# A change to a kernel

A Trainium2 kernel in raw Bass for eight cores. Each change is traced through the code before it is run; then its result is given, and at the end why.

## The inputs

From the reference program:

~~~python
kernel_name = 'mk_seq_postln_d1_jaxref_4096_18357c'
def setup_inputs(seed: int = 0):
    np.random.seed(seed)
    _w = jnp.asarray
    def _L0_attn_setup():
        import jax, jax.numpy as jnp
        import numpy as np
        NUM_HEADS = 32
        NUM_KV_HEADS = 8
        HEAD_DIM = 128
        HIDDEN = 4096
        BLOCK_SIZE = 16
        NUM_BLOCKS = 512
        BLOCKS_PER_REQ = 256
        B, S = (1, 2048)
        ROPE_BASE = 10000.0
        def _rope_cos_sin(seq_len, dim, dtype):
            inv_freq = 1.0 / ROPE_BASE ** (jnp.arange(0, dim, 2, dtype=jnp.float32) / dim)
            t = jnp.arange(seq_len, dtype=jnp.float32)
            freqs = jnp.outer(t, inv_freq)
            emb = jnp.concatenate([freqs, freqs], -1)
            return (jnp.cos(emb).astype(dtype), jnp.sin(emb).astype(dtype))
        def _rotate_half(x):
            d = x.shape[-1] // 2
            return jnp.concatenate([-x[..., d:], x[..., :d]], axis=-1)
        key = jax.random.key(seed)
        ks = jax.random.split(key, 6)
        sc = 0.02
        return {'hidden_states': jax.random.normal(ks[0], (B, S, HIDDEN), jnp.float32), 'k_cache': jax.random.normal(ks[1], (NUM_BLOCKS, NUM_KV_HEADS, BLOCK_SIZE, HEAD_DIM), jnp.float32), 'v_cache': jax.random.normal(ks[2], (NUM_BLOCKS, NUM_KV_HEADS, BLOCK_SIZE, HEAD_DIM), jnp.float32), 'Wq': jax.random.normal(ks[3], (HIDDEN, HIDDEN), jnp.float32) * sc, 'Wo': jax.random.normal(ks[4], (HIDDEN, HIDDEN), jnp.float32) * sc, 'block_table': jax.random.randint(ks[5], (BLOCKS_PER_REQ,), 0, NUM_BLOCKS, jnp.int32)}
    _L0_attn_in = _L0_attn_setup()
    def _L0_ffn_setup():
        import jax, jax.numpy as jnp
        import numpy as np
        UNITS = 4096
        INPUT_SIZE = 4096
        COMPRESSED = INPUT_SIZE * UNITS // 8
        key = jax.random.key(seed)
        k1, k2 = jax.random.split(key)
        x = jax.random.normal(k1, (2, 4096, INPUT_SIZE), dtype=jnp.float32)
        kernel = jax.random.randint(k2, (COMPRESSED,), -1, 2, dtype=jnp.int32).astype(jnp.int8)
        return {'x': x, 'kernel': kernel}
    _L0_ffn_in = _L0_ffn_setup()
    _d = {
        "L0_attn_hidden_states": _L0_attn_in["hidden_states"],
        "L0_attn_k_cache": _L0_attn_in["k_cache"],
        "L0_attn_v_cache": _L0_attn_in["v_cache"],
        "L0_attn_Wq": _L0_attn_in["Wq"],
        "L0_attn_Wo": _L0_attn_in["Wo"],
        "L0_attn_block_table": _L0_attn_in["block_table"],
        "L0_ffn_kernel": _L0_ffn_in["kernel"],
    }
    _x0 = _d["L0_attn_hidden_states"]
    _d["L0_attn_hidden_states"] = jax.random.normal(jax.random.fold_in(jax.random.key(seed), 1), (4, 4096, 4096), dtype=_x0.dtype)
    del _x0
    return _d
~~~

## The kernel

This version passes the check below.

~~~python
import contextlib
import numpy as np
import ml_dtypes
import concourse.bass as bass
import concourse.mybir as mybir
from concourse.bass import IndirectOffsetOnAxis
from concourse.bass_utils import run_bass_kernel_spmd
F32 = mybir.dt.float32
BF16 = mybir.dt.bfloat16
I32 = mybir.dt.int32
I8 = mybir.dt.int8
AF = mybir.ActivationFunctionType
ALU = mybir.AluOpType
NCORES = 8
T = 2048
D = 4096
NH = 32
HD = 128
NKV = 8
NBLK, BS, NSEL = 512, 16, 256
HT = T // 2
NSTEP = 16
NU = 32
UNITS = NSTEP * 4 * NU
NROW = T // 128
NOB = 16
SCALE = float(np.float32(1.0) / np.float32(np.sqrt(np.float32(128.0))))
CSHIFT = 10.0
EPS = 1e-5
SEQ = 4096
_NC_CACHE = None
def _host_tables(core):
    inv_freq = (np.float32(1.0) /
                np.power(np.float32(10000.0),
                         np.arange(0, HD, 2, dtype=np.float32) / np.float32(HD)))
    t = np.arange(SEQ, dtype=np.float32)
    freqs = np.outer(t, inv_freq).astype(np.float32)
    emb = np.concatenate([freqs, freqs], -1)
    cos = np.cos(emb).astype(np.float32)
    sin = np.sin(emb).astype(np.float32)
    off = (core % 2) * T
    cosT = np.ascontiguousarray(cos[off:off + T].T)
    sinT = np.ascontiguousarray(sin[off:off + T].T)
    sinT[64:] = -sinT[64:]
    return cosT.astype(ml_dtypes.bfloat16), sinT.astype(ml_dtypes.bfloat16)
def _staged_order():
    pro = ([("x", i) for i in range(4)] + [("wq", 0)] + [("x", i) for i in range(4, 8)]
           + [("k", 0), ("wq", 1), ("wq", 2)])
    heads = [[] for _ in range(64)]
    heads[0] = [("wq", 3), ("wq", 4)]
    heads[1] = [("k", 1), ("wq", 5)]
    heads[2] = [("wq", 6), ("wq", 7)]
    heads[3] = [("wq", 8), ("wq", 9)]
    for hd in range(4, 27):
        if hd % 4 == 1:
            heads[hd].append(("k", hd // 4 + 1))
            continue
        if hd % 4 == 2:
            heads[hd].append(("wq", hd + 5))
        if hd + 6 < 32:
            heads[hd].append(("wq", hd + 6))
    heads[28] = [("x", 8), ("x", 9)]
    heads[29] = [("x", 10), ("x", 11), ("x", 12)]
    heads[30] = [("x", 13), ("x", 14), ("x", 15), ("k", 8)]
    for hd in range(32, 64):
        heads[hd].append(("wo", hd - 32))
        if hd % 4 == 1 and hd // 4 + 1 < NSTEP:
            heads[hd].append(("k", hd // 4 + 1))
    return pro, heads
PRO, HEADS = _staged_order()
ITEM = {it: k for k, it in enumerate(PRO + [it for one in HEADS for it in one])}
STAGED = {}
_seen = [0, 0]
for _it, _k in ITEM.items():
    _seen[_k % 2] += 32 if _it[0] == "k" else 16
    STAGED[_it] = _seen[_k % 2]
TURNED = PRO[:10]
def _moved(it):
    k = ITEM[it]
    return 16 * (k // 2 + 1 - len(TURNED) // 2)
def _turned(k):
    return ("v_t", "a_t")[k % 2], k // 2 + 1
def _proj(u):
    if u >= 0 and u % NU == 1:
        u += 1
    if u < NU:
        return 64 + 6 * max(0, u - 15)
    if u < 992:
        return min(2048, 96 + 2 * (u + 1) + min(96, max(0, u - 31)))
    if u < 1024:
        return 2048 + 3 * (u - 991)
    return min(4096, 2144 + 2 * (u - 1023))
ROTATE = {}
for _u in range(UNITS):
    for _t in range(_proj(_u - 1) // 32, _proj(_u) // 32):
        ROTATE.setdefault(_u + 1, []).append(_t)
NV = 16
def _added(u):
    hd, j = divmod(u, NU)
    return NV * hd + max(1, j // 2)
def _sum_bank(hd, half):
    if hd == 63:
        return 7 - half
    return 7 - (_proj((hd + 1) * NU + (9, 11)[half] - 1) // 32) % 2
START = (0, 0, 2, 4, 16, 18, 22, 24, 32, 34, 38, 40, 48, 50, 54, 56)
NPOS = START[-1] + NOB
TILES = [(q, row) for q in range(NPOS) for row in range(NROW) if START[row] <= q < START[row] + NOB]
LAST = [TILES.index((START[row] + NOB - 1, row)) for row in range(NROW)]
PASSED = [0]
for _q in range(NPOS):
    PASSED.append(PASSED[-1] + sum(q == _q for q, _ in TILES))
BEHIND = {"first": 0, "fold": 2, "ffn0": 6, "add0": 7, "ffn1": 8, "add1": 9, "second": 11}
STAGES = {}
_at = -6
for _row in range(NROW):
    _at = max(LAST[_row], _at + 6)
    for _name, _d in BEHIND.items():
        STAGES.setdefault(_at + _d, []).append((_name, _row))
NTILE = max(STAGES) + 1
MOMENTS = {}
for _w in range(NTILE):
    for _name, _row in STAGES.get(_w, ()):
        if _name in ("first", "add1"):
            MOMENTS[_name, _row] = len(MOMENTS) + 1
def _quarter(m, k):
    kind, i = TURNED[k // 4]
    c = k % 4 * 8
    if kind == "x":
        return m.xT.rearrange("p (c t) -> p c t", t=HT)[:, c:c + 8, i * 128:(i + 1) * 128]
    to = m.wqT[0] if kind == "wq" else m.K[0]
    return to.rearrange("p (c o) -> p c o", o=128)[:, c:c + 8, :]
class _Mem:
    pass
SEMS = (
    "d_const", "d_id", "d_stg0", "d_stg1", "d_tr0", "d_tr1", "d_v0", "d_v1", "d_cs",
    "d_wst0", "d_wst1", "d_wl0", "d_wl1", "d_wos", "d_wb0", "d_wb1", "d_cx0", "d_cx1",
    "d_ct0", "d_ct1", "d_ct2", "d_ct3", "d_ct4", "d_z0", "d_z1", "d_z2", "d_z3", "d_z4", "d_z5",
    "d_xs", "d_y0", "d_y1", "d_y2", "d_y3", "d_y4", "d_y5", "d_fk",
    "d_r0", "d_r1", "d_r2", "d_r3",
    "p_t", "p_a", "p_s", "p_ctx", "p_sum", "p_w", "p_f",
    "a_t", "a_e", "a_cx", "a_sr", "a_std",
    "v_idx", "v_t", "v_ro", "v_q", "v_acc", "v_rec", "v_cx", "v_w", "v_l", "v_mv", "v_fold", "v_f",
    "v_y",
)
def sync_program(e, m):
    def slot(it):
        return m.stg[ITEM[it] % 2]
    def transpose(it, out):
        e.wait_ge(m.d_stg[ITEM[it] % 2], STAGED[it])
        e.dma_start(out=out, in_=slot(it), transpose=True).then_inc(m.d_tr[ITEM[it] % 2], 16)
    def x_block(i):
        if i == 8:
            e.wait_ge(m.p_a, 64)
        o = (i % 8) * 128
        transpose(("x", i), m.xT.rearrange("p (c t) -> p c t", t=HT)[:, :, o:o + 128])
    def wq_block(n):
        if n >= 2:
            e.wait_ge(m.p_a, 2 * n - 2)
            e.wait_ge(m.d_wst[n % 2], 16 * min(n // 2, 16))
        if n < 32:
            transpose(("wq", n), m.wqT[n % 2].rearrange("p (c o) -> p c o", o=128))
        else:
            e.dma_start(out=m.wqT[n % 2], in_=m.wqTs[n - 32, :, :]).then_inc(m.d_wl[n % 2], 16)
    def wq_store(n):
        if n:
            e.wait_ge(m.d_tr[ITEM["wq", n] % 2], _moved(("wq", n)))
        e.dma_start(out=m.wqTs[n, :, :], in_=m.wqT[n % 2]).then_inc(m.d_wst[n % 2], 16)
    def k_block(s):
        if s >= 2:
            e.wait_ge(m.p_s, 128 * (s - 1))
        transpose(("k", s), m.K[s % 2].rearrange("p (c q) -> p c q", q=128))
    def wo_block(i):
        if i:
            e.wait_ge(m.d_wos, 16 * i)
        transpose(("wo", i), m.wor.rearrange("p (c o) -> p c o", o=128))
    def wo_store(i):
        e.wait_ge(m.d_tr[ITEM["wo", i] % 2], _moved(("wo", i)))
        e.dma_start(out=m.woTs[i, :, :], in_=m.wor).then_inc(m.d_wos, 16)
    def cx_store(hd):
        s, h = divmod(hd, 4)
        head = (s % 8) * 4 + h
        t0 = (s // 8) * HT
        e.wait_ge(m.v_cx, hd + 1)
        e.dma_start(out=m.ctx_s[head, :, t0:t0 + HT], in_=m.ctxn[hd % 2]
                    ).then_inc(m.d_cx[hd % 2], 16)
    def tables(half):
        if half:
            e.wait_ge(m.v_ro, 64)
        t0 = half * HT
        e.dma_start(out=m.cos, in_=m.cos_in[:, t0:t0 + HT]).then_inc(m.d_cs, 16)
        e.dma_start(out=m.sin, in_=m.sin_in[:, t0:t0 + HT]).then_inc(m.d_cs, 16)
    def wo_load(q):
        if q < 2:
            e.wait_ge(m.p_a, 128)
        else:
            e.wait_ge(m.p_w, PASSED[q - 1])
        if q < NOB:
            e.wait_ge(m.d_wos, 16 * (2 * q + 2))
        b = q % NOB
        for h in range(2):
            e.dma_start(out=m.woT[q % 2][:, h * 4096:(h + 1) * 4096],
                        in_=m.woTs[2 * b + h, :, :]).then_inc(m.d_wb[q % 2], 16)
    def cx_load(row):
        if row == 4:
            e.wait_ge(m.p_s, UNITS)
        elif row > 4:
            e.wait_ge(m.p_w, LAST[row - 5] + 1)
        for k in range(2):
            e.wait_ge(m.d_cx[k], 16 * (16 if row < 8 else 32))
        e.dma_start(out=m.ctxT[row % 5].rearrange("p (h t) -> p h t", t=128),
                    in_=m.ctx_s[:, :, row * 128:(row + 1) * 128].rearrange("h d t -> d h t")
                    ).then_inc(m.d_ct[row % 5], 16)
    e.dma_start(out=m.ident, in_=m.ident_c).then_inc(m.d_id, 16)
    e.dma_start(out=m.idx[:, :], in_=m.bt_in.rearrange("(b p) -> p b", p=128),
                allow_slow_non_contiguous=True).then_inc(m.d_const, 16)
    e.dma_start(out=m.ones[:, :], in_=m.ones_c).then_inc(m.d_const, 16)
    e.dma_start(out=m.konst[:, :], in_=m.konst_c).then_inc(m.d_const, 16)
    tables(0)
    wq_block(1)
    e.wait_ge(m.a_t, 2 * 5)
    e.wait_ge(m.v_t, 2 * 5)
    wq_store(0)
    wq_block(2)
    wq_store(1)
    wq_store(2)
    for hd in range(64):
        if hd < 28 and hd != 2:
            n = hd + 3 if hd == 0 else hd + 3 if hd == 1 else hd + 4
            wq_block(n)
            wq_store(n)
        if hd == 2:
            wq_block(5)
            wq_store(5)
        if hd in (28, 29):
            wq_block(hd + 4)
        if hd == 32:
            wq_block(34)
        if hd == 29:
            for i in range(8, 11):
                x_block(i)
            tables(1)
        if hd == 30:
            x_block(12)
            x_block(13)
        if hd:
            cx_store(hd - 1)
        if hd == 2:
            wq_block(6)
            wq_store(6)
        if hd == 29:
            x_block(11)
        if hd == 30:
            x_block(14)
            x_block(15)
        if 32 <= hd < 61:
            wq_block(hd + 3)
        if hd == 30:
            k_block(8)
        elif hd % 4 == 1 and hd // 4 + 1 < NSTEP and hd != 29:
            k_block(hd // 4 + 1)
        if hd >= 32:
            if hd > 32:
                wo_store(hd - 33)
            wo_block(hd - 32)
        if hd == 62:
            wo_load(0)
            wo_load(1)
            for row in range(4):
                cx_load(row)
    wo_store(31)
    wo_load(2)
    wo_load(3)
    cx_store(63)
    cx_load(4)
    for q in range(2, NPOS):
        if q + 2 < NPOS:
            wo_load(q + 2)
        for row in range(NROW - 5):
            if START[row] + NOB == q + 1:
                cx_load(row + 5)
def gpsimd_program(e, m):
    def stage(it):
        k = ITEM[it]
        kind, i = it
        if k >= 12:
            e.wait_ge(m.d_tr[k % 2], 16 * (k // 2 - 5))
        elif k >= 2:
            e.wait_ge(m.p_t, 4 * (k - 1))
        if kind != "k":
            src = {"x": m.x_in, "wq": m.wq_in, "wo": m.wo_in}[kind]
            e.dma_start(out=m.stg[k % 2], in_=src[i * 128:(i + 1) * 128, :]
                        ).then_inc(m.d_stg[k % 2], 16)
            return
        hk = i % NKV
        if i == 0:
            e.wait_ge(m.v_idx, 16)
        for b in range(2):
            e.indirect_dma_start(m.stg[k % 2][:, b * 2048:(b + 1) * 2048], None,
                                 m.kc_in.rearrange("b h r d -> (b h) (r d)"),
                                 IndirectOffsetOnAxis(m.idxh[:, b * 8 + hk:b * 8 + hk + 1], 0)
                                 ).then_inc(m.d_stg[k % 2], 16)
        if i >= 2:
            e.wait_ge(m.p_ctx, 128 * (i - 1))
        for b in range(2):
            e.indirect_dma_start(m.V[i % 2][:, b * 2048:(b + 1) * 2048], None,
                                 m.vc_in.rearrange("b h r d -> (b h) (r d)"),
                                 IndirectOffsetOnAxis(m.idxh[:, b * 8 + hk:b * 8 + hk + 1], 0)
                                 ).then_inc(m.d_v[i % 2], 16)
    def x_load(row):
        e.dma_start(out=m.z[row % 6], in_=m.x_in[row * 128:(row + 1) * 128, :]
                    ).then_inc(m.d_z[row % 6], 16)
    def fw_load(c):
        e.dma_start(out=m.fw[c], in_=m.fk_in[c * 128:(c + 1) * 128, :]).then_inc(m.d_fk, 16)
    def y_store(row):
        e.wait_ge(m.v_y, row + 1)
        e.dma_start(out=m.y_out[row * 128:(row + 1) * 128, :], in_=m.z[row % 6]
                    ).then_inc(m.d_y[row % 6], 16)
    e.wait_ge(m.d_id, 16)
    for it in PRO:
        stage(it)
    for one in HEADS:
        for it in one:
            stage(it)
    e.wait_ge(m.p_a, 128)
    x_load(0)
    for k in range(2):
        e.wait_ge(m.d_tr[k], 16 * ((len(ITEM) + 1 - k) // 2 - 5))
    x_load(1)
    e.wait_ge(m.p_ctx, UNITS)
    e.wait_ge(m.v_acc, NV * 64)
    x_load(2)
    e.wait_ge(m.p_sum, 128)
    x_load(3)
    e.wait_ge(m.d_wos, 16 * 32)
    for c in range(4):
        e.wait_ge(m.p_w, 8 + 4 * c)
        fw_load(c)
    e.wait_ge(m.v_cx, 64)
    for k in range(2):
        e.wait_ge(m.d_cx[k], 16 * 32)
    for row in (4, 5):
        e.wait_ge(m.p_w, 8 * row - 8)
        x_load(row)
    for row in range(NROW):
        y_store(row)
        if row + 6 < NROW:
            e.wait_ge(m.d_y[row % 6], 16 * (row // 6 + 1))
            x_load(row + 6)
    for k in range(6):
        e.wait_ge(m.d_y[k], 16 * ((NROW + 5 - k) // 6))
def tensor_program(e, m):
    PA = m.PA
    in_bank = {6: None, 7: None}
    sums_in = {6: 0, 7: 0}
    sums = 0
    def bank(b, n=512):
        return PA[:, b * 512:b * 512 + n]
    def turn(i):
        if i == 0:
            e.wait_ge(m.d_id, 16)
        it = TURNED[i]
        e.wait_ge(m.d_stg[i % 2], STAGED[it])
        for k in range(4 * i, 4 * i + 4):
            if k >= 3:
                taker, count = _turned(k - 3)
                if taker == "v_t":
                    e.wait_ge(m.v_t, count)
                else:
                    e.wait_ge(m.a_t, count)
            for c in range(8):
                o = (k % 4) * 1024 + c * 128
                p = (k % 3) * 1024 + c * 128
                mm = e.matmul(PA[:, p:p + 128], m.stg[i % 2][:, o:o + 128], m.ident,
                              start=True, stop=True)
            mm.then_inc(m.p_t, 1)
    def project(k):
        a, c = divmod(k, 32)
        n, tt = divmod(a, 2)
        b = 6 + a % 2
        if c == 0:
            if tt == 0:
                if n == 0:
                    e.wait_ge(m.v_t, 10)
                    e.wait_ge(m.a_t, 10)
                elif n < 32:
                    e.wait_ge(m.d_tr[ITEM["wq", n] % 2], _moved(("wq", n)))
                else:
                    e.wait_ge(m.d_wl[n % 2], 16 * ((n - 32) // 2 + 1))
            if a == 1:
                e.wait_ge(m.v_t, 18)
                e.wait_ge(m.a_t, 18)
            if n == 32:
                x0 = n // 4 + tt * 4
                for x in range(x0, x0 + 4):
                    e.wait_ge(m.d_tr[ITEM["x", x] % 2], _moved(("x", x)))
            if a >= 2:
                e.wait_ge(m.v_ro, a - 1)
            if sums_in[b]:
                e.wait_ge(m.a_sr, sums_in[b])
            in_bank[b] = a
        mm = e.matmul(bank(b), m.wqT[n % 2][:, c * 128:(c + 1) * 128],
                      m.xT[:, c * HT + tt * 512:c * HT + tt * 512 + 512],
                      start=(c == 0), stop=(c == 31))
        if c == 31:
            mm.then_inc(m.p_a, 1)
    def scores(u):
        s = u // 128
        hd, j = divmod(u, NU)
        if u % 128 == 0:
            if s:
                e.wait_ge(m.d_tr[ITEM["k", s] % 2], _moved(("k", s)))
            else:
                e.wait_ge(m.v_t, 20)
                e.wait_ge(m.a_t, 20)
        if j == 0:
            e.wait_ge(m.v_q, 2 * hd + 2)
        if u >= 2:
            e.wait_ge(m.a_e, u - 1)
        kc = m.K[s % 2][:, j * 128:(j + 1) * 128]
        b = (u % 2) * 2
        q = m.qT[:, (hd % 4) * HT:(hd % 4 + 1) * HT]
        e.matmul(bank(b), kc, q[:, 0:512], start=True, stop=True)
        e.matmul(bank(b + 1), kc, q[:, 512:HT], start=True, stop=True
                 ).then_inc(m.p_s, 1)
    def context(u):
        s = u // 128
        hd, j = divmod(u, NU)
        if u % 128 == 0:
            e.wait_ge(m.d_v[s % 2], 32 * (s // 2 + 1))
        e.wait_ge(m.a_e, u + 1)
        if j == 0 and hd:
            e.wait_ge(m.a_cx, hd)
        vc = m.V[s % 2][:, j * 128:(j + 1) * 128]
        E = m.E[u % 14]
        e.matmul(bank(4), vc, E[:, 0:512], start=(j == 0), stop=(j == 31))
        e.matmul(bank(5), vc, E[:, 512:1024], start=(j == 0), stop=(j == 31)
                 ).then_inc(m.p_ctx, 1)
    def head_sums(hd, half):
        nonlocal sums
        b = _sum_bank(hd, half)
        e.wait_ge(m.v_acc, NV * (hd + 1))
        if in_bank[b] is not None:
            e.wait_ge(m.v_ro, in_bank[b] + 1)
        if sums_in[b]:
            e.wait_ge(m.a_sr, sums_in[b])
        sums += 1
        sums_in[b] = sums
        o = half * 512
        e.matmul(bank(b)[0:1, :], m.ones[:, 0:1], m.acc[:, o:o + 512], start=True, stop=True
                 ).then_inc(m.p_sum, 1)
    def out_tile(w):
        q, row = TILES[w]
        if w == 0:
            e.wait_ge(m.a_e, UNITS)
        if w == PASSED[q]:
            e.wait_ge(m.d_wb[q % 2], 32 * (q // 2 + 1))
        if q == START[row]:
            e.wait_ge(m.d_ct[row % 5], 16 * (row // 5 + 1))
        if w >= 4:
            e.wait_ge(m.v_w, w - 3)
        wo = m.woT[q % 2].rearrange("p (h c o) -> p c h o", h=2, o=128)
        for c in range(NH):
            mm = e.matmul(bank(w % 4, 256), m.ctxT[row % 5][:, c * 128:(c + 1) * 128],
                          wo[:, c, :, :], start=(c == 0), stop=(c == NH - 1))
        mm.then_inc(m.p_w, 1)
    def ffn(row, half):
        if half == 0:
            e.wait_ge(m.d_xs, 16 * (row + 1))
            if row == 0:
                e.wait_ge(m.d_fk, 64)
                e.wait_ge(m.a_cx, 64)
                e.wait_ge(m.a_sr, 128)
        if row or half:
            e.wait_ge(m.v_f, 2 * row + half)
        for ic in range(4):
            for nn in range(4):
                o = half * 2048 + nn * 512
                mm = e.matmul(bank(4 + nn), m.xsT[:, ic * 128:(ic + 1) * 128],
                              m.fw[ic][:, o:o + 512], start=(ic == 0), stop=(ic == 3))
        mm.then_inc(m.p_f, 1)
    for i, it in enumerate(TURNED):
        turn(i)
        if it == ("wq", 0):
            for k in range(32):
                project(k)
        elif it == ("x", 7):
            for k in range(32, 64):
                project(k)
    scores(0)
    for u in range(UNITS):
        hd, j = divmod(u, NU)
        if u + 1 < UNITS:
            scores(u + 1)
        if j == 0 and hd:
            context(u - 1)
        elif j == 2:
            context(u - 2)
            context(u - 1)
        elif j >= 3:
            context(u - 1)
        if hd and j in (9, 11):
            head_sums(hd - 1, j // 11)
        for k in range(_proj(u - 1), _proj(u)):
            project(k)
    context(UNITS - 1)
    head_sums(63, 0)
    head_sums(63, 1)
    for w in range(NTILE):
        if w < len(TILES):
            out_tile(w)
        for name, row in STAGES.get(w, ()):
            if name == "ffn0":
                ffn(row, 0)
            elif name == "ffn1":
                ffn(row, 1)
def scalar_program(e, m):
    PA = m.PA
    def evacuate(hd):
        e.wait_ge(m.p_ctx, NU * (hd + 1))
        if hd:
            e.wait_ge(m.v_cx, hd)
        e.copy(m.cxf, PA[:, 2048:3072]).then_inc(m.a_cx, 1)
    def sums_row(hd, half):
        b = _sum_bank(hd, half)
        e.wait_ge(m.p_sum, 2 * hd + half + 1)
        if hd:
            e.wait_ge(m.v_cx, hd)
        e.copy(m.rcp[0:1, half * 512:(half + 1) * 512], PA[0:1, b * 512:b * 512 + 512]
               ).then_inc(m.a_sr, 1)
    def row_out(hd):
        e.wait_ge(m.a_sr, 2 * hd + 2)
        e.dma_start(out=m.sum_s[hd % 2:hd % 2 + 1, :], in_=m.rcp[0:1, :]).then_inc(m.d_r0, 16)
    def row_in(hd):
        e.wait_ge(m.d_r0, 16 * (hd + 1))
        e.dma_start(out=m.scol[:, :], in_=m.sum_s[hd % 2, :].rearrange("(p i) -> p i", i=8)
                    ).then_inc(m.d_r1, 16)
    def inverse_out(hd):
        e.wait_ge(m.v_rec, hd + 1)
        e.dma_start(out=m.inv_s[hd % 2, :].rearrange("(p i) -> p i", i=8), in_=m.rcol[:, :]
                    ).then_inc(m.d_r2, 16)
    def inverse_in(hd):
        e.wait_ge(m.d_r2, 16 * (hd + 1))
        e.dma_start(out=m.rcp, in_=m.inv_s[hd % 2, :].partition_broadcast(128)
                    ).then_inc(m.d_r3, 16)
    def xs_transpose(row):
        e.wait_ge(m.v_fold, row + 1)
        if row:
            e.wait_ge(m.p_f, 2 * row)
        e.dma_start(out=m.xsT.rearrange("p (c t) -> p c t", t=128), in_=m.xsb, transpose=True
                    ).then_inc(m.d_xs, 16)
    def deviation(k, row):
        mv = m.mv[row % 2]
        e.wait_ge(m.v_mv, k)
        e.activation(mv[:, 2:3], mv[:, 1:2], AF.Sqrt, m.konst[:, 1:2], 1.0).then_inc(m.a_std, 1)
    for k in range(1, 4 * len(TURNED), 2):
        p = (k % 3) * 1024
        e.wait_ge(m.p_t, k + 1)
        e.copy(_quarter(m, k), PA[:, p:p + 1024].rearrange("p (c o) -> p c o", o=128)
               ).then_inc(m.a_t, 1)
    e.wait_ge(m.d_const, 48)
    for u in range(UNITS):
        hd, j = divmod(u, NU)
        e.wait_ge(m.p_s, u + 1)
        if u >= 14:
            e.wait_ge(m.p_ctx, u - 13)
            e.wait_ge(m.v_acc, _added(u - 14))
        b = (u % 2) * 1024
        e.activation(m.E[u % 14], PA[:, b:b + 1024], AF.Exp, m.konst[:, 0:1], SCALE
                     ).then_inc(m.a_e, 1)
        if not hd:
            continue
        if j == 1:
            evacuate(hd - 1)
        if j in (11, 14):
            sums_row(hd - 1, j // 14)
        if j == 15:
            row_out(hd - 1)
        if j == 17:
            row_in(hd - 1)
        if j == 22:
            inverse_out(hd - 1)
        if j == 25:
            inverse_in(hd - 1)
    evacuate(63)
    sums_row(63, 0)
    sums_row(63, 1)
    row_out(63)
    row_in(63)
    inverse_out(63)
    inverse_in(63)
    for (name, row), k in MOMENTS.items():
        deviation(k, row)
        if name == "first":
            xs_transpose(row)
def vector_program(e, m):
    PA = m.PA
    steps = 0
    def rotate(a):
        b = 6 + a % 2
        t0 = (a % 2) * 512
        ps = PA[:, b * 512:b * 512 + 512]
        e.wait_ge(m.d_cs, 32 * (a // 64 + 1))
        e.wait_ge(m.p_a, a + 1)
        if a:
            e.wait_ge(m.v_q, a)
        e.tensor_mul(m.t1[0:64, :], ps[64:128, :], m.sin[64:128, t0:t0 + 512])
        e.tensor_mul(m.t1[64:128, :], ps[0:64, :], m.sin[0:64, t0:t0 + 512])
        e.tensor_mul(m.t2, ps, m.cos[:, t0:t0 + 512]).then_inc(m.v_ro, 1)
        n = a // 2
        o = (n % 4) * HT + t0
        if n >= 4 and t0 == 0:
            e.wait_ge(m.p_s, NU * (n - 3))
        e.wait_ge(m.v_ro, a + 1)
        e.tensor_add(m.qT[:, o:o + 512], m.t1, m.t2).then_inc(m.v_q, 1)
    def add_pair(hd, g):
        E = m.E2[(hd * 16 + g) % 7]
        e.wait_ge(m.a_e, hd * NU + 2 * g + 2)
        if g == 1:
            if hd:
                e.wait_ge(m.v_acc, NV * hd)
            e.tensor_add(m.acc2, m.E2[(hd * 16) % 7], E).then_inc(m.v_acc, 1)
        else:
            e.wait_ge(m.v_acc, NV * hd + g - 1)
            e.tensor_add(m.acc2, m.acc2, E).then_inc(m.v_acc, 1)
    def halves(hd):
        if hd:
            e.wait_ge(m.p_sum, 2 * hd)
        e.wait_ge(m.v_acc, NV * hd + NV - 1)
        e.tensor_add(m.acc, m.acc2[:, 0:1024], m.acc2[:, 1024:2048]).then_inc(m.v_acc, 1)
    def normalize(hd):
        e.wait_ge(m.a_cx, hd + 1)
        e.wait_ge(m.d_r3, 16 * (hd + 1))
        if hd >= 2:
            e.wait_ge(m.d_cx[hd % 2], 16 * (hd // 2))
        e.tensor_mul(m.ctxn[hd % 2], m.cxf, m.rcp).then_inc(m.v_cx, 1)
    def invert(hd):
        e.wait_ge(m.d_r1, 16 * (hd + 1))
        if hd:
            e.wait_ge(m.d_r2, 16 * hd)
        e.reciprocal(m.rcol[:, :], m.scol[:, :]).then_inc(m.v_rec, 1)
    def step():
        nonlocal steps
        steps += 1
        return steps
    def out_tile(w):
        q, row = TILES[w]
        z = m.z[row % 6][:, q % NOB * 256:(q % NOB + 1) * 256]
        e.wait_ge(m.p_w, w + 1)
        if q == START[row]:
            e.wait_ge(m.d_z[row % 6], 16 * (row // 6 + 1))
        e.tensor_add(z, PA[:, (w % 4) * 512:(w % 4) * 512 + 256], z).then_inc(m.v_w, 1)
    def moments(row, c0, c1):
        z, bn = m.z[row % 6], m.bn[row % 2]
        for c in range(c0, c1):
            e.bn_stats(bn[:, 6 * c:6 * c + 6], z[:, c * 512:(c + 1) * 512]).then_inc(m.v_l, 1)
            step()
    def together(row):
        e.wait_ge(m.v_l, steps)
        e.bn_aggr(m.mv[row % 2][:, 0:2], m.bn[row % 2][:, :]).then_inc(m.v_mv, 1)
    def scale_row(row, name, sem):
        mv, z = m.mv[row % 2], m.z[row % 6]
        e.wait_ge(m.a_std, MOMENTS[name, row])
        e.reciprocal(mv[:, 3:4], mv[:, 2:3]).then_inc(m.v_l, 1)
        e.wait_ge(m.v_l, step())
        e.tensor_scalar(z, z, mv[:, 0:1], mv[:, 3:4], op0=ALU.subtract, op1=ALU.mult
                        ).then_inc(sem, 1)
    def fold(row):
        z = m.z[row % 6]
        scale_row(row, "first", m.v_l)
        e.wait_ge(m.v_l, step())
        e.tensor_add(m.f1, z[:, 0:1024], z[:, 1024:2048]).then_inc(m.v_l, 1)
        for o in (2048, 3072):
            e.wait_ge(m.v_l, step())
            e.tensor_add(m.f1, m.f1, z[:, o:o + 1024]).then_inc(m.v_l, 1)
        e.wait_ge(m.v_l, step())
        if row:
            e.wait_ge(m.d_xs, 16 * row)
        e.tensor_add(m.xsb, m.f1[:, 0:512], m.f1[:, 512:1024]).then_inc(m.v_fold, 1)
    def add_ffn(row, half):
        zh = m.z[row % 6][:, half * 2048:(half + 1) * 2048]
        e.wait_ge(m.p_f, 2 * row + half + 1)
        e.tensor_add(zh, PA[:, 2048:4096], zh).then_inc(m.v_f, 1)
        e.wait_ge(m.v_f, 2 * row + half + 1)
        moments(row, 4 * half, 4 * half + 4)
    e.wait_ge(m.d_const, 48)
    for b in range(2):
        for hk in range(NKV):
            e.tensor_scalar(m.idxh[:, b * 8 + hk:b * 8 + hk + 1], m.idx[:, b:b + 1], 8, hk,
                            op0=ALU.mult, op1=ALU.add).then_inc(m.v_idx, 1)
    for k in range(0, 4 * len(TURNED), 2):
        p = (k % 3) * 1024
        e.wait_ge(m.p_t, k + 1)
        e.tensor_copy(_quarter(m, k), PA[:, p:p + 1024].rearrange("p (c o) -> p c o", o=128)
                      ).then_inc(m.v_t, 1)
        if k == 22:
            rotate(0)
        if k == 38:
            rotate(1)
    for u in range(UNITS):
        hd, j = divmod(u, NU)
        if j % 2 and j >= 3:
            add_pair(hd, j // 2)
        if j == 31:
            halves(hd)
        for a in ROTATE.get(u, ()):
            rotate(a)
        if hd and j == 18:
            invert(hd - 1)
        if hd and j == 27:
            normalize(hd - 1)
    invert(63)
    normalize(63)
    for w in range(NTILE):
        if w < len(TILES):
            out_tile(w)
        for name, row in STAGES.get(w, ()):
            if name == "first":
                e.wait_ge(m.v_w, LAST[row] + 1)
                moments(row, 0, 8)
                together(row)
            elif name == "fold":
                fold(row)
            elif name == "add0":
                add_ffn(row, 0)
            elif name == "add1":
                add_ffn(row, 1)
                together(row)
            elif name == "second":
                scale_row(row, "add1", m.v_y)
def build_nc():
    nc = bass.Bass("TRN2", target_bir_lowering=False)
    m = _Mem()
    def dram(name, shape, dtype, kind="Internal"):
        return nc.dram_tensor(name, shape, dtype, kind=kind).ap()
    m.x_in = dram("x_in", [T, D], F32, "ExternalInput")
    m.wq_in = dram("wq_in", [D, D], F32, "ExternalInput")
    m.wo_in = dram("wo_in", [D, D], F32, "ExternalInput")
    m.kc_in = dram("kc_in", [NBLK, NKV, BS, HD], F32, "ExternalInput")
    m.vc_in = dram("vc_in", [NBLK, NKV, BS, HD], F32, "ExternalInput")
    m.bt_in = dram("bt_in", [NSEL], I32, "ExternalInput")
    m.fk_in = dram("fk_in", [512, D], I8, "ExternalInput")
    m.cos_in = dram("cos_in", [HD, T], BF16, "ExternalInput")
    m.sin_in = dram("sin_in", [HD, T], BF16, "ExternalInput")
    m.y_out = dram("y_out", [T, D], F32, "ExternalOutput")
    m.wqTs = dram("wqT_s", [32, 128, 4096], BF16)
    m.woTs = dram("woT_s", [32, 128, 4096], BF16)
    m.ctx_s = dram("ctx_s", [NH, HD, T], BF16)
    m.sum_s = dram("sum_s", [2, HT], F32)
    m.inv_s = dram("inv_s", [2, HT], F32)
    m.ones_c = nc.inline_tensor(np.ones((128, 1), dtype=np.float32), name="ones_c").ap()
    m.ident_c = nc.inline_tensor(np.eye(128, dtype=np.float32).astype(ml_dtypes.bfloat16),
                                 name="ident_c").ap()
    m.konst_c = nc.inline_tensor(
        np.tile(np.array([[-CSHIFT, EPS, 0.0, 0.0]], dtype=np.float32), (128, 1)),
        name="konst_c").ap()
    base = (nc.sbuf_base + 63) // 64 * 64
    def at(name, off, cols, dtype):
        return nc.alloc_sbuf_tensor_at(name, [128, cols], dtype, offset=base + off)[:, :]
    m.xT = at("xT", 0, 32768, BF16)
    m.qT = at("qT", 65536, 4096, BF16)
    m.E2 = [at(f"E{k}", 73728 + 4096 * k if k < 6 else 176128, 2048, BF16) for k in range(7)]
    m.E = [m.E2[k // 2][:, k % 2 * 1024:(k % 2 + 1) * 1024] for k in range(14)]
    m.ident = at("ident", 73728, 128, BF16)
    m.K = [at(f"K{k}", 98304 + 8192 * k, 4096, BF16) for k in range(2)]
    m.V = [at(f"V{k}", 114688 + 8192 * k, 4096, BF16) for k in range(2)]
    m.wqT = [at(f"wqT{k}", 131072 + 8192 * k, 4096, BF16) for k in range(2)]
    m.stg = [at(f"stg{k}", 147456 + 8192 * k, 4096, BF16) for k in range(2)]
    m.acc2 = at("acc2", 163840, 2048, F32)
    m.acc = at("acc", 172032, 1024, F32)
    m.rcp = at("rcp", 180224, 1024, F32)
    m.cxf = at("cxf", 184320, 1024, F32)
    m.ctxn = [at(f"ctxn{k}", 188416 + 2048 * k, 1024, BF16) for k in range(2)]
    m.t1 = at("ta", 192512, 512, F32)
    m.t2 = at("tb", 194560, 512, F32)
    m.cos = at("cos", 196608, 1024, BF16)
    m.sin = at("sin", 198656, 1024, BF16)
    m.wor = at("wor", 200704, 4096, BF16)
    m.woT = [at(f"woT{k}", 16384 * k, 8192, BF16) for k in range(2)]
    m.ctxT = [at(f"ctxT{k}", 32768 + 8192 * k, 4096, BF16) for k in range(5)]
    m.z = [at(f"z{k}", o, 4096, F32)
           for k, o in enumerate((131072, 147456, 73728, 163840, 180224, 90112))]
    m.fw = [at(f"fw{k}", o, 4096, BF16) for k, o in enumerate((106496, 114688, 122880, 196608))]
    m.f1 = at("fold", 204800, 1024, F32)
    m.xsb = at("xsb", 208896, 512, BF16)
    m.xsT = at("xsT", 209920, 512, BF16)
    m.idx = nc.alloc_sbuf_tensor_at("idx", [128, 2], I32, offset=base + 210944)
    m.idxh = nc.alloc_sbuf_tensor_at("idxh", [128, 16], I32, offset=base + 211008)
    m.ones = nc.alloc_sbuf_tensor_at("ones", [128, 1], F32, offset=base + 211072)
    m.konst = nc.alloc_sbuf_tensor_at("konst", [128, 4], F32, offset=base + 211136)
    m.scol = nc.alloc_sbuf_tensor_at("scol", [128, 8], F32, offset=base + 211200)
    m.rcol = nc.alloc_sbuf_tensor_at("rcol", [128, 8], F32, offset=base + 211232)
    m.mv = [nc.alloc_sbuf_tensor_at(f"mv{k}", [128, 8], F32, offset=base + 211264 + 32 * k)
            for k in range(2)]
    m.bn = [nc.alloc_sbuf_tensor_at(f"bn{k}", [128, 48], F32, offset=base + 211328 + 192 * k)
            for k in range(2)]
    m.PA = nc.alloc_psum_tensor("PA", [128, 4096], F32)
    with contextlib.ExitStack() as es:
        s = {name: es.enter_context(nc.semaphore(name)) for name in SEMS}
        m.d_const, m.d_cs, m.d_wos, m.d_fk = s["d_const"], s["d_cs"], s["d_wos"], s["d_fk"]
        m.d_stg = [s["d_stg0"], s["d_stg1"]]
        m.d_tr = [s["d_tr0"], s["d_tr1"]]
        m.d_v = [s["d_v0"], s["d_v1"]]
        m.d_wst = [s["d_wst0"], s["d_wst1"]]
        m.d_wl = [s["d_wl0"], s["d_wl1"]]
        m.d_wb = [s["d_wb0"], s["d_wb1"]]
        m.d_cx = [s["d_cx0"], s["d_cx1"]]
        m.d_ct = [s["d_ct0"], s["d_ct1"], s["d_ct2"], s["d_ct3"], s["d_ct4"]]
        m.d_z = [s["d_z0"], s["d_z1"], s["d_z2"], s["d_z3"], s["d_z4"], s["d_z5"]]
        m.d_y = [s["d_y0"], s["d_y1"], s["d_y2"], s["d_y3"], s["d_y4"], s["d_y5"]]
        m.d_xs = s["d_xs"]
        m.d_r0, m.d_r1, m.d_r2, m.d_r3 = s["d_r0"], s["d_r1"], s["d_r2"], s["d_r3"]
        m.p_a, m.p_s, m.p_ctx = s["p_a"], s["p_s"], s["p_ctx"]
        m.p_sum, m.p_w, m.p_f = s["p_sum"], s["p_w"], s["p_f"]
        m.a_e, m.a_cx, m.a_sr, m.a_std = s["a_e"], s["a_cx"], s["a_sr"], s["a_std"]
        m.v_idx, m.v_ro, m.v_q, m.v_acc = s["v_idx"], s["v_ro"], s["v_q"], s["v_acc"]
        m.v_rec, m.v_cx, m.v_w, m.v_l = s["v_rec"], s["v_cx"], s["v_w"], s["v_l"]
        m.v_mv, m.v_fold, m.v_f, m.v_y = s["v_mv"], s["v_fold"], s["v_f"], s["v_y"]
        m.d_id = s["d_id"]
        m.p_t, m.a_t, m.v_t = s["p_t"], s["a_t"], s["v_t"]
        with nc.Block() as block:
            @block.sync
            def _(e):
                sync_program(e, m)
            @block.gpsimd
            def _(e):
                gpsimd_program(e, m)
            @block.tensor
            def _(e):
                tensor_program(e, m)
            @block.vector
            def _(e):
                vector_program(e, m)
            @block.scalar
            def _(e):
                scalar_program(e, m)
    return nc
def _get_nc():
    global _NC_CACHE
    if _NC_CACHE is None:
        _NC_CACHE = build_nc()
    return _NC_CACHE
def kernel(L0_attn_hidden_states, L0_attn_k_cache, L0_attn_v_cache,
           L0_attn_Wq, L0_attn_Wo, L0_attn_block_table, L0_ffn_kernel):
    x = np.ascontiguousarray(np.asarray(L0_attn_hidden_states, dtype=np.float32)
                             .reshape(16384, D))
    wq = np.ascontiguousarray(np.asarray(L0_attn_Wq, dtype=np.float32))
    wo = np.ascontiguousarray(np.asarray(L0_attn_Wo, dtype=np.float32))
    kc = np.ascontiguousarray(np.asarray(L0_attn_k_cache, dtype=np.float32))
    vc = np.ascontiguousarray(np.asarray(L0_attn_v_cache, dtype=np.float32))
    bt = np.ascontiguousarray(np.asarray(L0_attn_block_table, dtype=np.int32))
    fk = np.ascontiguousarray(np.asarray(L0_ffn_kernel, dtype=np.int8).reshape(512, D))
    nc = _get_nc()
    in_maps = []
    for c in range(NCORES):
        cosT, sinT = _host_tables(c)
        in_maps.append({
            "x_in": np.ascontiguousarray(x[c * T:(c + 1) * T]),
            "wq_in": wq, "wo_in": wo, "kc_in": kc, "vc_in": vc,
            "bt_in": bt, "fk_in": fk,
            "cos_in": cosT, "sin_in": sinT,
        })
    res = run_bass_kernel_spmd(nc, in_maps, core_ids=list(range(NCORES)))
    out = np.concatenate([np.asarray(r["y_out"]) for r in res.results], axis=0)
    return out.reshape(4, 4096, 4096)
if __name__ == "__main__":
    build_nc()
    print("build ok")
~~~

## The check

Each version is built for the chip and then run in the instruction-level simulator with its race detector on. The run must end, and the outputs must be finite and agree with the reference within bounds. A version can fail by a data race, a semaphore race, a deadlock, NaN or inf, wrong values, a read of memory that it has not written, or a refusal by the build. The simulator fills memory that was never written with NaN and refuses most reads of bytes that still belong to an earlier tile.

## Change 1, to the kernel above

~~~diff
--- before.py
+++ after.py
@@ -105,6 +105,14 @@
 START = (0, 0, 2, 4, 16, 18, 22, 24, 32, 34, 38, 40, 48, 50, 54, 56)
 NPOS = START[-1] + NOB
 TILES = [(q, row) for q in range(NPOS) for row in range(NROW) if START[row] <= q < START[row] + NOB]
+EARLY = 2
+def _early(u):
+    first = UNITS - 28
+    if u < first:
+        return 0
+    return min(64, 2 * (u - first + 1) + max(0, u - first - 15))
+def _tile_bank(w):
+    return 6 + w if w < EARLY else w % 4
 LAST = [TILES.index((START[row] + NOB - 1, row)) for row in range(NROW)]
 PASSED = [0]
 for _q in range(NPOS):
@@ -242,6 +250,12 @@
         if hd == 30:
             x_block(12)
             x_block(13)
+        if hd == 62:
+            wo_store(29)
+            wo_block(30)
+            wo_load(0)
+            cx_load(0)
+            cx_load(1)
         if hd:
             cx_store(hd - 1)
         if hd == 2:
@@ -258,23 +272,23 @@
             k_block(8)
         elif hd % 4 == 1 and hd // 4 + 1 < NSTEP and hd != 29:
             k_block(hd // 4 + 1)
-        if hd >= 32:
+        if hd >= 32 and hd != 62:
             if hd > 32:
                 wo_store(hd - 33)
             wo_block(hd - 32)
         if hd == 62:
-            wo_load(0)
             wo_load(1)
-            for row in range(4):
-                cx_load(row)
+            cx_load(2)
+            cx_load(3)
     wo_store(31)
     wo_load(2)
     wo_load(3)
-    cx_store(63)
-    cx_load(4)
     for q in range(2, NPOS):
         if q + 2 < NPOS:
             wo_load(q + 2)
+        if q == 6:
+            cx_store(63)
+            cx_load(4)
         for row in range(NROW - 5):
             if START[row] + NOB == q + 1:
                 cx_load(row + 5)
@@ -443,26 +457,38 @@
             e.wait_ge(m.v_ro, in_bank[b] + 1)
         if sums_in[b]:
             e.wait_ge(m.a_sr, sums_in[b])
+        if hd == 63:
+            e.wait_ge(m.v_w, EARLY)
         sums += 1
         sums_in[b] = sums
         o = half * 512
         e.matmul(bank(b)[0:1, :], m.ones[:, 0:1], m.acc[:, o:o + 512], start=True, stop=True
                  ).then_inc(m.p_sum, 1)
+    def out_mm(k):
+        w, c = divmod(k, NH)
+        q, row = TILES[w]
+        b = _tile_bank(w)
+        if c == 0:
+            if w == EARLY:
+                e.wait_ge(m.a_e, UNITS)
+            if w == PASSED[q]:
+                e.wait_ge(m.d_wb[q % 2], 32 * (q // 2 + 1))
+            if q == START[row]:
+                e.wait_ge(m.d_ct[row % 5], 16 * (row // 5 + 1))
+            if w < EARLY:
+                e.wait_ge(m.v_ro, in_bank[b] + 1)
+                if sums_in[b]:
+                    e.wait_ge(m.a_sr, sums_in[b])
+            elif w >= EARLY + 4:
+                e.wait_ge(m.v_w, w - 3)
+        wo = m.woT[q % 2].rearrange("p (h c o) -> p c h o", h=2, o=128)
+        mm = e.matmul(bank(b, 256), m.ctxT[row % 5][:, c * 128:(c + 1) * 128],
+                      wo[:, c, :, :], start=(c == 0), stop=(c == NH - 1))
+        if c == NH - 1:
+            mm.then_inc(m.p_w, 1)
     def out_tile(w):
-        q, row = TILES[w]
-        if w == 0:
-            e.wait_ge(m.a_e, UNITS)
-        if w == PASSED[q]:
-            e.wait_ge(m.d_wb[q % 2], 32 * (q // 2 + 1))
-        if q == START[row]:
-            e.wait_ge(m.d_ct[row % 5], 16 * (row // 5 + 1))
-        if w >= 4:
-            e.wait_ge(m.v_w, w - 3)
-        wo = m.woT[q % 2].rearrange("p (h c o) -> p c h o", h=2, o=128)
-        for c in range(NH):
-            mm = e.matmul(bank(w % 4, 256), m.ctxT[row % 5][:, c * 128:(c + 1) * 128],
-                          wo[:, c, :, :], start=(c == 0), stop=(c == NH - 1))
-        mm.then_inc(m.p_w, 1)
+        for k in range(w * NH, (w + 1) * NH):
+            out_mm(k)
     def ffn(row, half):
         if half == 0:
             e.wait_ge(m.d_xs, 16 * (row + 1))
@@ -502,12 +528,15 @@
             head_sums(hd - 1, j // 11)
         for k in range(_proj(u - 1), _proj(u)):
             project(k)
+        for k in range(_early(u - 1), _early(u)):
+            out_mm(k)
     context(UNITS - 1)
-    head_sums(63, 0)
-    head_sums(63, 1)
-    for w in range(NTILE):
+    for w in range(EARLY, NTILE):
         if w < len(TILES):
             out_tile(w)
+        if w == 4:
+            head_sums(63, 0)
+            head_sums(63, 1)
         for name, row in STAGES.get(w, ()):
             if name == "ffn0":
                 ffn(row, 0)
@@ -644,11 +673,12 @@
         return steps
     def out_tile(w):
         q, row = TILES[w]
+        b = _tile_bank(w)
         z = m.z[row % 6][:, q % NOB * 256:(q % NOB + 1) * 256]
         e.wait_ge(m.p_w, w + 1)
         if q == START[row]:
             e.wait_ge(m.d_z[row % 6], 16 * (row // 6 + 1))
-        e.tensor_add(z, PA[:, (w % 4) * 512:(w % 4) * 512 + 256], z).then_inc(m.v_w, 1)
+        e.tensor_add(z, PA[:, b * 512:b * 512 + 256], z).then_inc(m.v_w, 1)
     def moments(row, c0, c1):
         z, bn = m.z[row % 6], m.bn[row % 2]
         for c in range(c0, c1):
@@ -708,11 +738,13 @@
             invert(hd - 1)
         if hd and j == 27:
             normalize(hd - 1)
-    invert(63)
-    normalize(63)
     for w in range(NTILE):
         if w < len(TILES):
             out_tile(w)
+        if w == 7:
+            invert(63)
+        if w == 12:
+            normalize(63)
         for name, row in STAGES.get(w, ()):
             if name == "first":
                 e.wait_ge(m.v_w, LAST[row] + 1)
~~~

### Trace

1. Hunks in order.
- Constants: `EARLY`, `_early`, `_tile_bank`. Tiles 0 and 1 move to banks 6 and 7; the others keep `w % 4`.
- Sync, hd 62: `wo_store(29)`, `wo_block(30)`, `wo_load(0)`, `cx_load(0)`, `cx_load(1)` come ahead of `cx_store(61)`. `wo_load(1)` and `cx_load(2)`, `cx_load(3)` stay behind it. The general wo lines skip 62.
- Sync tail: `cx_store(63)` and `cx_load(4)` move to q == 6.
- Tensor: `head_sums(63)` gains `v_w >= 2`. `out_mm` splits a tile into 32 matmuls, and 64 of them run inside the unit loop. `head_sums(63)` comes after tile 4.
- Vector: tile bank changed; `invert(63)` after tile 7, `normalize(63)` after tile 12.

2. Tile numbers. q=0 has rows 0,1; q=1 rows 0,1; q=2 and q=3 rows 0-2; q=4 to 15 four rows. PASSED = 0,2,4,7,10,14,18,22,26. Tiles 0 and 1 are both q=0 (woT[0]); tile 2 is q=1; tile 4 is (2, row 0); tile 6 is (2, row 2); tile 13 is (4, row 3).

3. `_early` by hand. first = 2020. u=2019 gives 0, u=2020 gives 2, u=2035 gives 32, u=2036 gives 34+1=35, u=2045 gives 52+10=62, u=2046 gives min(64, 65)=64, u=2047 gives 64. So k=0..63 are each issued once, tile 1 starts at u=2036 (hd 63, j=20), and the tail resumes at w=2. No tile is lost or doubled.

4. Do the early tiles share banks 6 and 7 with projections? `_proj` reaches 4096 at u=1999, so a=126 (bank 6) and a=127 (bank 7) are over before 2020. `in_bank` is {6:126, 7:127}, and `e.wait_ge(m.v_ro, in_bank[b] + 1)` asks 127 and 128. The last rotation is ROTATE[2000], which is before anything on Vector that depends on the early tiles. Closed.

5. Do they share a bank with the row sums? Head 61: `_proj(1992)=4082`, 4082//32=127, bank 6; `_proj(1994)=4086`, bank 6 again. Head 62, at u=2025 and 2027: 4096//32=128, bank 7 for both halves. Tile 0 is open in bank 6 from 2020 to 2035, so the head 62 sums with `start=True` in bank 7 clear nothing of it. Tile 1 opens bank 7 at 2036 after both sums. The waits are evaluated with the current dictionary: tile 0 asks a_sr >= 124, tile 1 asks a_sr >= 126. Scalar gives 126 at hd 63, j=14 (u=2030), and needs p_s only up to 2031 there, with p_ctx, v_acc, p_sum and v_cx counts that come from work ahead of tile 1; `scores(2037)` is already issued. No cycle, and no read left in either bank. By the Trainium skill's PSUM page a `first_mm` clears only its own bank, and the 32 matmuls of a tile stay one group despite the scores and contexts between them, since those use banks 0-5.

6. Head 63's sums: half 0 in bank 7, half 1 in bank 6. Vector reads tiles 1 and 0 there. `e.wait_ge(m.v_w, EARLY)` orders both reads first. Scalar's `sums_row(63, ...)` uses the same `_sum_bank` and waits for p_sum 127 and 128. `ffn(0,0)` writes banks 4-7 only after a_cx 64 and a_sr 128, and Tensor has already seen v_w 2. Closed.

7. Banks 0-3. Tile 2 goes to bank 2, 3 to 3, 4 to 0, 5 to 1. Scalar reads score banks until the last exp; `if w == EARLY: e.wait_ge(m.a_e, UNITS)` covers all four. Tiles 2-5 have no v_w wait, as none has a tile predecessor in its bank. Tile 6 (bank 2) waits v_w >= 3, which is tile 2 read; tile 7 waits 4. Closed.

8. Are the operands of tiles 0 and 1 present? woT[0], ctxT[0] and ctxT[1] lie over xT. `wo_load(0)` waits p_a 128 before them on sync, so every xT read is complete. Tensor waits d_wb[0] >= 32, d_ct[0] >= 16 and d_ct[1] >= 16. `cx_load` waits d_cx[0] and d_cx[1] >= 256, the stores of heads 0-31, which hold tokens 0-1023; stores still in flight write tokens 1024 on. `wo_load(0)` needs d_wos 32, and `wo_block(30)` has already waited 480. Sync order at hd 62 is store 29, block 30, as before.

9. Can Tensor at u=2020 starve sync? The moved group needs p_a 128 (u=1999), the wo 30 staging (gpsimd, held by d_tr only) and d_cx values long reached. It stands before `cx_store(61)`, which needs v_cx 62 from hd 62, j=27. Nothing there needs a unit at or past 2020. Closed.

10. woT reuse. `wo_load(2)` waits p_w >= PASSED[1] = 2: both early tiles complete. `wo_load(3)` waits 4. d_wb[0] gets its second 32 only after the first was met. The p_w increments are on last matmuls, and the Trainium skill's TensorE page says matmuls complete in program order.

11. Tail deadlock question. Tensor before `head_sums(63)`: tiles 2, 3 need `wo_load(1)`, tile 4 needs `wo_load(2)`; then v_w 2. Vector's tiles 0 and 1 need d_z[0] (p_a 128) and d_z[1] (all transposes, the last being `wo_block(31)` at hd 63, which needs `cx_store(62)` and v_cx 63 at j=27). Neither needs p_sum 128. Vector tile 6 needs z2: p_ctx 2048 and v_acc 1024, available. Vector tile 7 needs p_w 8, from Tensor w=7 with v_w 4. Then `invert(63)` waits d_r1, fed by Scalar after p_sum 128, already passed by Tensor. `inverse_out` waits v_rec 64, then d_r3; Vector tile 12 needs p_w 13 (`wo_load(4)` at p_w 7), then `normalize(63)`. Tile 13 needs z3, loaded after p_sum 128. Open chain throughout.

12. Sync at q == 6: `wo_load(8)` waits p_w 22, then `cx_store(63)` waits v_cx 64. Tensor reaches 22 with weights up to q=6, loaded earlier, and v_w 18; Vector passes 12 on the way. gpsimd's `fw_load` waits 8, 12, 16, 20, then v_cx 64 and d_cx 512, then p_w 24 and 32. Rows 4 and 5 begin at q=16 and 18, so nothing is owed sooner. `cx_load(4)` waits p_s 2048 for qT; rows 8 on are loaded at q=19 or later, after `cx_store(63)`, and wait 512.

13. Overlaid buffers with head 63's tail delayed. z3 covers acc2, acc and E6: its load waits p_sum 128, after the last read of acc. z4 covers rcp, cxf, ctxn, t1 and t2: its load waits v_cx 64 and both d_cx at 512, so the late normalize and its store are finished. scol and rcol are overlaid by nothing. fw[0..2] lie on K1, V0, V1, free since p_ctx 2048. fw[3] lies on cos, sin and the head of wor: v_acc 1024 follows the rotations, and d_wos 512 covers wor. The fold buffer is first written after tile 54+2, past wor's last store.

14. Vector's `v_l` count: the moved `invert` and `normalize` use v_rec and v_cx only, so `steps` is unchanged; first moments come at w=54, after both. Scalar's order (inverse_in(63), then deviations) holds, since v_mv comes later too. Operands of the new matmul are the old ones with a different bank, 256 columns in one bank.

15. Weighing. No cycle, uncovered bank or overlay was found. The riskiest new access is tile 1 in bank 7 against head 62's sums and their Scalar read, closed by `e.wait_ge(m.a_sr, sums_in[b])` with 126; next is head 63's sums over tiles 0 and 1, closed by `e.wait_ge(m.v_w, EARLY)`. The forecast is a pass.

Verdict before the run: it passes the check (chance of passing: 91 in 100).

### Result

The version passed the check. It also gave the right result on a Trainium2 chip.

## Why change 1 passed

A near version deadlocked:

~~~text
DeadlockException: Deadlock detected!
simulate(): machine quiescent with 5 timeline(s) still parked — deadlock:
  Core 0: PE waits for SP, SP waits for DVE, DVE waits for PE.
  Core 0: PE is stuck at I-19524 (EventSemaphore, just before kernel.py:484): d_wb0 (Sem114) is 64 and must be >= 96. SP I-779 (DMACopy, kernel.py:209) would add 16, but comes 8 instructions after I-771, where SP is stuck; 67 more instructions would add to it.
  Core 0: SP is stuck at I-771 (EventSemaphore, just before kernel.py:192): v_cx (Sem159) is 63 and must be >= 64. DVE I-32970 (TensorTensor, kernel.py:663) would add 1, but comes 9 instructions after I-32961, where DVE is stuck.
[cut]
~~~

From that version to this one:

~~~diff
--- before.py
+++ after.py
@@ -284,9 +284,10 @@
     wo_load(2)
     wo_load(3)
-    cx_store(63)
-    cx_load(4)
     for q in range(2, NPOS):
         if q + 2 < NPOS:
             wo_load(q + 2)
+        if q == 6:
+            cx_store(63)
+            cx_load(4)
         for row in range(NROW - 5):
             if START[row] + NOB == q + 1:
~~~

The most fragile place is the delayed `normalize(63)`. It now follows tile 12 on Vector, while `cx_store(63)` on sync waits for it with `e.wait_ge(m.v_cx, hd + 1)`, which is 64. Sync also issues the weight loads that Tensor needs to reach tile 12. The line `if q == 6:` keeps this open: `wo_load(4)` through `wo_load(8)` are issued before the store, and tile 12 is at q = 4.

The near version puts `cx_store(63)` ahead of the loop. SP stops at I-771 with v_cx at 63, and `wo_load(4)`, whose first copy is I-779, lies behind it. PE stops at the first tile of q = 4, tile 10, which needs d_wb0 at 32*(4//2+1) = 96 and finds 64. The message does not print DVE's semaphore. Counting back nine instructions from the multiply of `normalize(63)` gives the wait of `out_tile(10)`, so very likely p_w >= 11. That closes the cycle PE, SP, DVE.

The deciding rule comes from the code and the message: an engine's program goes no further than a wait that is unmet, so a wait must not stand before the work that leads to its own increment.

The trace in hindsight. Steps 11 and 12 decided it. Step 11 places `normalize(63)` behind p_w 13 and `wo_load(4)` at p_w 7. Step 12 shows that `wo_load(8)` waits p_w 22 ahead of `cx_store(63)`, so Vector is past tile 12. Recounted, PASSED[3] = 7 and PASSED[7] = 22 hold, as do the `_early` values, the banks and the a_sr counts 124 and 126.



Step 15 names the bank 7 reuse as the riskiest access. Its closing line holds, but the near run broke at the store's place, which step 12 had closed. The pass settles the doubts about the delayed tail and the early tiles in the simulator. The chip's correct result is one separate run. No step rested on left-out lines.

To carry over. When a producer is moved later on one engine to stand behind other work, find the engine that waits for it and check that everything leading to the producer, such as loads for intervening tiles, is issued before that wait.
